# Causal masking in the row-maximum pass: a masked reduction on the Vector engine in place of an accumulated mask matmul

A Trainium2 kernel in raw Bass, reviewed for correctness before it was run.

## The reference

~~~python
import numpy as np
import jax
import jax.numpy as jnp
def _softmax(x, axis=-1):
    return jax.nn.softmax(x, axis=axis)
def _gelu(x):
    return jax.nn.gelu(x, approximate=True)
def _silu(x):
    return jax.nn.silu(x)
def _sigmoid(x):
    return jax.nn.sigmoid(x)
def _layernorm(x, axis=-1, eps=1e-05):
    m = jnp.mean(x, axis=axis, keepdims=True)
    v = jnp.var(x, axis=axis, keepdims=True)
    return (x - m) / jnp.sqrt(v + eps)
def _scatter_add(tgt, idx, src, axis=0):
    return tgt.at[idx].add(src)
def _segment_sum(src, seg, n):
    return jax.ops.segment_sum(src, seg, n)
kernel_name = 'mk_seq_preln_d1_jaxref_r4_4aedbe'
def setup_inputs(seed: int=0):
    np.random.seed(seed)
    _w = jnp.asarray
    def _L0_attn_setup():
        import jax, jax.numpy as jnp
        import numpy as np
        N_EMBD = 256
        N_HEAD = 16
        HEAD_DIM = N_EMBD // N_HEAD
        KV_RANK = 64
        Q_RANK = 128
        ROPE_DIM = 32
        B, T = (2, 512)
        EPS = 1e-06
        def _rope_tables(T, dim):
            inv_freq = 1.0 / 10000.0 ** (np.arange(0, dim, 2, dtype=np.float32) / dim)
            t = np.arange(T, dtype=np.float32)
            freqs = np.outer(t, inv_freq)
            emb = np.concatenate([freqs, freqs], -1)
            return (jnp.asarray(np.cos(emb)), jnp.asarray(np.sin(emb)))
        def _apply_rope(x, cos, sin):
            d2 = x.shape[-1] // 2
            x1, x2 = (x[..., :d2], x[..., d2:])
            rot = jnp.concatenate([-x2, x1], axis=-1)
            return x * cos[None, None, :, :] + rot * sin[None, None, :, :]
        key = jax.random.key(seed)
        ks = jax.random.split(key, 10)
        def w(k, fan_in, fan_out):
            return jax.random.normal(k, (fan_in, fan_out), dtype=jnp.float32) * fan_in ** (-0.5)
        return {'x': jax.random.normal(ks[0], (B, T, N_EMBD), dtype=jnp.float32), 'W_kv': w(ks[1], N_EMBD, KV_RANK), 'g_kv': jnp.ones((KV_RANK,), dtype=jnp.float32), 'W_kdec': w(ks[2], KV_RANK, N_HEAD * HEAD_DIM), 'W_vdec': w(ks[3], KV_RANK, N_HEAD * HEAD_DIM), 'W_q': w(ks[4], N_EMBD, Q_RANK), 'W_qdec': w(ks[5], Q_RANK, N_HEAD * HEAD_DIM), 'W_krope': w(ks[6], N_EMBD, N_HEAD * ROPE_DIM), 'W_qrope': w(ks[7], Q_RANK, N_HEAD * ROPE_DIM), 'W_o': w(ks[8], N_HEAD * HEAD_DIM, N_EMBD)}
    _L0_attn_in = _L0_attn_setup()
    def _L0_ffn_setup():
        import jax, jax.numpy as jnp
        import numpy as np
        DIM = 256
        HIDDEN = 768
        SCALE = 1.0 / 127.0
        def _dequant(w_int, dtype):
            return w_int.astype(dtype) * jnp.asarray(SCALE, dtype)
        key = jax.random.key(seed)
        k_x, k_g, k_u, k_d = jax.random.split(key, 4)
        x = jax.random.normal(k_x, (4, 512, DIM), dtype=jnp.float32)
        w_gate = jax.random.randint(k_g, (HIDDEN, DIM), -127, 128, dtype=jnp.int32)
        w_up = jax.random.randint(k_u, (HIDDEN, DIM), -127, 128, dtype=jnp.int32)
        w_down = jax.random.randint(k_d, (DIM, HIDDEN), -127, 128, dtype=jnp.int32)
        return {'x': x, 'w_gate': w_gate, 'w_up': w_up, 'w_down': w_down}
    _L0_ffn_in = _L0_ffn_setup()
    _d = {'L0_attn_x': _L0_attn_in['x'], 'L0_attn_W_kv': _L0_attn_in['W_kv'], 'L0_attn_g_kv': _L0_attn_in['g_kv'], 'L0_attn_W_kdec': _L0_attn_in['W_kdec'], 'L0_attn_W_vdec': _L0_attn_in['W_vdec'], 'L0_attn_W_q': _L0_attn_in['W_q'], 'L0_attn_W_qdec': _L0_attn_in['W_qdec'], 'L0_attn_W_krope': _L0_attn_in['W_krope'], 'L0_attn_W_qrope': _L0_attn_in['W_qrope'], 'L0_attn_W_o': _L0_attn_in['W_o'], 'L0_ffn_w_gate': _L0_ffn_in['w_gate'], 'L0_ffn_w_up': _L0_ffn_in['w_up'], 'L0_ffn_w_down': _L0_ffn_in['w_down']}
    _x0 = _d['L0_attn_x']
    _d['L0_attn_x'] = jax.random.normal(jax.random.fold_in(jax.random.key(seed), 1), (2, 2048, 256), dtype=_x0.dtype)
    del _x0
    return _d
def reference(L0_attn_x, L0_attn_W_kv, L0_attn_g_kv, L0_attn_W_kdec, L0_attn_W_vdec, L0_attn_W_q, L0_attn_W_qdec, L0_attn_W_krope, L0_attn_W_qrope, L0_attn_W_o, L0_ffn_w_gate, L0_ffn_w_up, L0_ffn_w_down):
    def _L0_attn_ref(x, W_kv, g_kv, W_kdec, W_vdec, W_q, W_qdec, W_krope, W_qrope, W_o):
        import jax, jax.numpy as jnp
        import numpy as np
        N_EMBD = 256
        N_HEAD = 16
        HEAD_DIM = N_EMBD // N_HEAD
        KV_RANK = 64
        Q_RANK = 128
        ROPE_DIM = 32
        B, T = (2, 512)
        EPS = 1e-06
        def _rope_tables(T, dim):
            inv_freq = 1.0 / 10000.0 ** (np.arange(0, dim, 2, dtype=np.float32) / dim)
            t = np.arange(T, dtype=np.float32)
            freqs = np.outer(t, inv_freq)
            emb = np.concatenate([freqs, freqs], -1)
            return (jnp.asarray(np.cos(emb)), jnp.asarray(np.sin(emb)))
        def _apply_rope(x, cos, sin):
            d2 = x.shape[-1] // 2
            x1, x2 = (x[..., :d2], x[..., d2:])
            rot = jnp.concatenate([-x2, x1], axis=-1)
            return x * cos[None, None, :, :] + rot * sin[None, None, :, :]
        Bx, Tx, C = x.shape
        kv_c = x @ W_kv
        kv_c = kv_c * jax.lax.rsqrt(jnp.mean(kv_c * kv_c, axis=-1, keepdims=True) + EPS) * g_kv
        q_c = x @ W_q
        def heads(y, d):
            return y.reshape(Bx, Tx, N_HEAD, d).transpose(0, 2, 1, 3)
        k_content = heads(kv_c @ W_kdec, HEAD_DIM)
        v = heads(kv_c @ W_vdec, HEAD_DIM)
        q_content = heads(q_c @ W_qdec, HEAD_DIM)
        k_rope = heads(x @ W_krope, ROPE_DIM)
        q_rope = heads(q_c @ W_qrope, ROPE_DIM)
        cos, sin = _rope_tables(Tx, ROPE_DIM)
        q_rope = _apply_rope(q_rope, cos, sin)
        k_rope = _apply_rope(k_rope, cos, sin)
        q = jnp.concatenate([q_content, q_rope], axis=-1)
        k = jnp.concatenate([k_content, k_rope], axis=-1)
        scale = 1.0 / jnp.sqrt(jnp.float32(q.shape[-1]))
        scores = jnp.einsum('bhqd,bhkd->bhqk', q, k) * scale
        causal = jnp.tril(jnp.ones((Tx, Tx), dtype=bool))
        scores = jnp.where(causal[None, None], scores, jnp.float32(-jnp.inf))
        attn = jax.nn.softmax(scores, axis=-1)
        out = jnp.einsum('bhqk,bhkd->bhqd', attn, v)
        out = out.transpose(0, 2, 1, 3).reshape(Bx, Tx, N_HEAD * HEAD_DIM)
        return out @ W_o
    def _L0_ffn_ref(x, w_gate, w_up, w_down):
        import jax, jax.numpy as jnp
        import numpy as np
        DIM = 256
        HIDDEN = 768
        SCALE = 1.0 / 127.0
        def _dequant(w_int, dtype):
            return w_int.astype(dtype) * jnp.asarray(SCALE, dtype)
        wg = _dequant(w_gate, x.dtype)
        wu = _dequant(w_up, x.dtype)
        wd = _dequant(w_down, x.dtype)
        gate = jnp.einsum('bsd,hd->bsh', x, wg)
        up = jnp.einsum('bsd,hd->bsh', x, wu)
        h = jax.nn.silu(gate) * up
        return jnp.einsum('bsh,dh->bsd', h, wd)
    x = L0_attn_x
    x = x + _L0_attn_ref(_layernorm(x, axis=-1), L0_attn_W_kv, L0_attn_g_kv, L0_attn_W_kdec, L0_attn_W_vdec, L0_attn_W_q, L0_attn_W_qdec, L0_attn_W_krope, L0_attn_W_qrope, L0_attn_W_o)
    x = x + _L0_ffn_ref(_layernorm(x, axis=-1), L0_ffn_w_gate, L0_ffn_w_up, L0_ffn_w_down)
    return x
_drawn_inputs = setup_inputs
def setup_inputs(seed=0):
    import zlib
    import numpy as np
    out = dict(_drawn_inputs(seed))
    spreads = {'L0_attn_g_kv': (1.0, 0.2)}
    factors = {}
    for name, (base, spread) in spreads.items():
        noise = np.random.default_rng([zlib.crc32(name.encode()), seed]).standard_normal(out[name].shape)
        drawn = base * np.exp(spread * noise) if base else spread * noise
        out[name] = jnp.asarray(drawn.astype(out[name].dtype))
    for name, factor in factors.items():
        out[name] = (out[name] * factor).astype(out[name].dtype)
    return out
~~~

## The kernel before

This version passed the check below.

Parts that the change does not touch are left out, as marked.

~~~python
from contextlib import ExitStack
import concourse.bass as bass
from concourse import mybir
F32 = mybir.dt.float32
F32R = mybir.dt.float32r
BF16 = mybir.dt.bfloat16
I32 = mybir.dt.int32
ALU = mybir.AluOpType
ACT = mybir.ActivationFunctionType
AX = mybir.AxisListType
P = 128
B, T, C = 2, 2048, 256
TPB = T // P
NT = B * TPB
H, HD, RD = 16, 16, 32
QD = HD + RD
SL = 64
G = 4
NG = H // G
QB = 512
NQ = T // QB
HID = 768
SCALE = 1.0 / 127.0
LN_EPS = 1e-5
RMS_EPS = 1e-6
SM = float(QD) ** -0.5
VW = 17
EARLY, SKIP, EVERY, LATE = 8, 4, 2, 38
class Engine:
    def __init__(self, sem):
# ... lines 31 to 34 left out
        self.only = set()
        self.branch = None
    def wait(self, *tokens):
        flat = [t for tok in tokens if tok is not None for t in (tok if isinstance(tok[0], tuple) else (tok,))]
        for tok in flat:
            sem, value = tok
            if self.seen.get(id(sem), 0) < value:
                self.seen[id(sem)] = value
                self.todo.append(lambda e, s=sem, v=value: e.wait_ge(s, v))
    def op(self, fn, *tokens, inc=True, only=False):
        self.wait(*tokens)
        if only:
            self.todo.append(fn)
            self.only.add(len(self.todo) - 1)
            return (self.sem, self.count)
        if inc:
            self.count += 1
            self.todo.append(lambda e: fn(e).then_inc(self.sem, 1))
        else:
            self.todo.append(fn)
        return (self.sem, self.count)
    def dma(self, out, in_, done, *tokens):
        self.wait(*tokens)
        sem, n = done
        n[0] += 16
        self.todo.append(lambda e: e.dma_start(out, in_).then_inc(sem, 16))
        return (sem, n[0])
    def run(self, e):
        at, flag = self.branch or (len(self.todo), None)
        for f in self.todo[:at]:
            f(e)
        if self.branch:
            value = e.value_load(flag, min_val=0, max_val=1)
            with e.If(value):
                for f in self.todo[at:]:
                    f(e)
            with e.Else():
                for i, f in enumerate(self.todo[at:]):
                    if at + i not in self.only:
                        f(e)
def build(nc, x, W_kv, g_kv, W_kdec, W_vdec, W_q, W_qdec, W_krope, W_qrope, W_o, wgT, wuT, wdT, cosd, sind, identd,
          maskd, qs, ks, aos, out):
    with ExitStack() as ctx:
        def sem(name):
            return ctx.enter_context(nc.semaphore(name))
        def dsem(name):
            return (sem(name), [0])
        pe, act, dve, pool, sp = (Engine(sem("s_" + n)) for n in ("pe", "act", "dve", "pool", "sp"))
        def sb(c, name, shape, dt=F32):
            return c.enter_context(nc.sbuf_tensor(name, shape, dt))
        ps = ctx.enter_context(nc.psum_tensor("ps", [P, 8, 512], F32))
        ident = sb(ctx, "ident", [P, P])
        identb = sb(ctx, "identb", [P, P], BF16)
        maskb = sb(ctx, "maskb", [P, P], BF16)
        negh = sb(ctx, "negh", [P, 1])
        flag = sb(ctx, "flag", [1, 1], I32)
        WH = sb(ctx, "WH", [P, 3, 1536], F32R)
        V = sb(ctx, "V", [P, NT, H, VW])
        tk = sb(ctx, "tk", [P, 2, 4, G * SL])
        tq = sb(ctx, "tq", [P, 2, 4, G * SL])
        d_c = dsem("d_c")
        d_m = dsem("d_mask")
        identb_ok = []
        ident_in = sp.dma(ident[:, :], identd, d_c)
        negh_ok = pool.op(lambda e: e.memset(negh[:, :], -0.5))
        vone_ok = pool.op(lambda e: e.memset(V[:, :, :, HD:VW], 1.0))
        def rsqrt(dst, src, ready):
            return pool.op(lambda e: e.tensor_tensor(dst, src, negh[:, :], ALU.pow), ready, negh_ok)
        def pe_split(dst, terms, *tokens, low=None):
            hh = [(ah, bh, False) for ah, al, bh, bl in terms]
            la = [(al, bh, low == "a") for ah, al, bh, bl in terms]
            lb = [(ah, bl, low == "b") for ah, al, bh, bl in terms]
            pairs = hh + (la + lb if low == "a" else lb + la)
            for i, (x, y, only) in enumerate(pairs):
                done = pe.op(lambda e, i=i, x=x, y=y: e.matmul(dst, x, y, start=i == 0, stop=i == len(pairs) - 1),
                             *tokens, inc=i == len(pairs) - 1, only=only)
            return done
        def phase1():
            c = ExitStack()
            qt = sb(c, "qt", [P, 3, H, SL])
            kt = sb(c, "kt", [P, 3, H, SL])
            WX = sb(c, "WX", [P, 2, 704])
            WKV = sb(c, "WKV", [P, 512])
            WQ = sb(c, "WQ", [P, 768])
            WXh, WXl = sb(c, "WXh", [P, 2, 704], F32R), sb(c, "WXl", [P, 2, 704], F32R)
            WKVh, WKVl = sb(c, "WKVh", [P, 512], F32R), sb(c, "WKVl", [64, 512], F32R)
            WQh, WQl = sb(c, "WQh", [P, 768], F32R), sb(c, "WQl", [P, 768], F32R)
            gk = sb(c, "gk", [64, 1])
            cos = sb(c, "cos", [P, TPB, RD])
            sin = sb(c, "sin", [P, TPB, RD])
            NB = 5
            xs = sb(c, "xs", [P, 4, C])
            xn = sb(c, "xn", [P, NB, C])
            st = sb(c, "st", [P, NB, 16])
            xTh = sb(c, "xTh", [P, NB, 2, P], F32R)
            xTl = sb(c, "xTl", [P, NB, 2, P], F32R)
            kq = sb(c, "kq", [P, NB, 192])
            kqTh = sb(c, "kqTh", [P, NB, 2, P], F32R)
            kqTl = sb(c, "kqTl", [P, NB, P], F32R)
            sq = sb(c, "sq", [P, 64])
            t1 = sb(c, "t1", [P, 2, 2, 512])
            t2 = sb(c, "t2", [P, 2, 2, 512])
            dx = [dsem(f"d_x{i}") for i in range(4)]
            x_in = [None] * 4
            def load_x(t):
                x_in[t % 4] = sp.dma(xs[:, t % 4, :], x[t * P:(t + 1) * P, :], dx[t % 4], free.get(("xs", t % 4)))
            dw = [dsem(f"d_w{i}") for i in range(3)]
            free = {}
            load_x(0)
            for dst, src in ((WX[:, :, 0:64], W_kv), (WX[:, :, 64:192], W_q), (WX[:, :, 192:704], W_krope)):
                wx_in = sp.dma(dst, src.rearrange("(k p) n -> p k n", p=P), dw[0])
            load_x(1)
            for dst, src in ((cos, cosd), (sin, sind)):
                table_in = sp.dma(dst[:, :, :], src.rearrange("(t p) n -> p t n", p=P), dw[1])
            load_x(2)
            for dst, src in ((gk[:, :], g_kv.rearrange("(p a) -> p a", a=1)),
                             (WKV[0:64, 0:256], W_kdec), (WKV[0:64, 256:512], W_vdec),
                             (WKV[64:P, 0:256], W_kdec), (WKV[64:P, 256:512], W_vdec),
                             (WQ[:, 0:256], W_qdec), (WQ[:, 256:768], W_qrope)):
                w_in = sp.dma(dst, src, dw[2])
            load_x(3)
            mask_in = sp.dma(maskb[:, :], maskd, d_m)
            split_ok = {}
            def splits():
                for name, w, hi, lo, ready in (("x", WX[:, :, :], WXh[:, :, :], WXl[:, :, :], wx_in),
                                               ("kv", WKV[:, :], WKVh[:, :], WKVl[:, :], w_in),
                                               ("q", WQ[:, :], WQh[:, :], WQl[:, :], w_in)):
                    a = act.op(lambda e, hi=hi, w=w: e.activation(hi, w, ACT.Copy), ready)
                    split_ok[name] = dve.op(lambda e, hi=hi, lo=lo, w=w: e.tensor_tensor(
                        lo, w[0:lo.shape[0]], hi[0:lo.shape[0]].bitcast(F32), ALU.subtract), a)
                    yield
                identb_ok.append(act.op(lambda e: e.activation(identb[:, :], ident[:, :], ACT.Copy),
                                        ident_in, mask_in))
            gap_ok = None
            for n in range(3):
                pool.op(lambda e, n=n: e.memset(qt[:, n, :, QD:SL], 0.0))
                pool.op(lambda e, n=n: e.memset(kt[:, n, :, QD:QD + 1], 1.0))
                gap_ok = pool.op(lambda e, n=n: e.memset(kt[:, n, :, QD + 1:SL], 0.0))
            wi = sb(c, "wi", [P, 1536], I32)
            wm = sb(c, "wm", [P, 4])
            dwi = dsem("d_wi")
            def ffn_weights():
                a = None
                for j, src in enumerate((wgT, wuT, wdT)):
                    w = sp.dma(wi[:, :].rearrange("p (k n) -> p k n", k=(2, 2, 6)[j]),
                               src.rearrange("(k p) n -> p k n", p=P), dwi, a)
                    yield
                    yield
                    a = act.op(lambda e, j=j: e.activation(WH[:, j, :], wi[:, :], ACT.Copy), w)
                    b_ = dve.op(lambda e, j=j: e.tensor_reduce(wm[:, j:j + 1], wi[:, :], AX.X, ALU.max,
                                                               apply_absolute_value=True), w)
                    a = (a, b_)
                    yield
                b_ = dve.op(lambda e: e.tensor_reduce(wm[:, 3:4], wm[:, 0:3], AX.X, ALU.max), b_)
                tr = pe.op(lambda e: e.transpose(ps[0:1, 1, 256:384], wm[:, 3:4], ident[:, :]), b_, ident_in,
                           free.get("b1"))
                a = dve.op(lambda e: e.tensor_reduce(wm[0:1, 1:2], ps[0:1, 1, 256:384], AX.X, ALU.max), tr)
                free["b1"] = a
                flag_ok.append(dve.op(lambda e: e.tensor_scalar(flag[:, :], wm[0:1, 1:2], 256.0, None, ALU.is_gt), a))
                yield
            dq = [dsem(f"d_q{i}") for i in range(3)]
            def tile(t):
                n, n3 = t % NB, t % 3
                b3 = t % 2
                def rope(j, bank, ready, dst, name):
                    y = ps[:, bank, :].rearrange("p (h d) -> p h d", h=H)
# ... lines 201 to 205 left out
                    dve.op(lambda e: e.tensor_tensor(u1, y, cb, ALU.mult), ready, table_in, free.get(("t", b3, j)),
                           inc=False)
                    dve.op(lambda e: e.tensor_tensor(u2[:, :, 0:16], y[:, :, 16:32], sa, ALU.mult), inc=False)
                    a = dve.op(lambda e: e.tensor_tensor(u2[:, :, 16:32], y[:, :, 0:16], sc, ALU.mult))
                    free[name] = a
                    a = pool.op(lambda e: e.tensor_tensor(dst[:, n3, :, 0:RD], u1, u2, ALU.add), a,
                                free.get(("kqt", n3)))
                    free[("t", b3, j)] = a
# ... lines 214 to 219 left out
                a = dve.op(lambda e: e.bn_aggr(s[:, 6:8], s[:, 0:6]), a)
                a = dve.op(lambda e: e.tensor_scalar(s[:, 8:9], s[:, 7:8], LN_EPS, None, ALU.add), a)
                r = rsqrt(s[:, 9:10], s[:, 8:9], a)
                yield
                a = dve.op(lambda e: e.scalar_tensor_tensor(out=s[:, 13:14], in0=s[:, 6:7], scalar=-1.0,
                                                            in1=s[:, 9:10], op0=ALU.mult, op1=ALU.mult), r)
                xn_ok = act.op(lambda e: e.activation(xn[:, n, :], xs[:, t % 4, :], ACT.Identity, bias=s[:, 13:14],
                                                      scale=s[:, 9:10]), a, free.get(("xn", n)))
                free[("xs", t % 4)] = xn_ok
                yield
                for k in range(2):
                    tr = pe.op(lambda e, k=k: e.transpose(ps[:, 0, k * P:(k + 1) * P],
                                                          xn[:, n, k * P:(k + 1) * P], ident[:, :]),
                               xn_ok, ident_in, free.get("b0"), inc=k == 1)
                free[("xn", n)] = tr
                xh = act.op(lambda e: e.activation(xTh[:, n, :, :].rearrange("p k t -> p (k t)"), ps[:, 0, 0:256],
                                                   ACT.Copy), tr, free.get(("xT", n)))
                xT_ok = dve.op(lambda e: e.tensor_tensor(xTl[:, n, :, :].rearrange("p k t -> p (k t)"),
                                                         ps[:, 0, 0:256],
# ... lines 239 to 242 left out
                p1 = pe_split(ps[:, 2, 0:256], [(xTh[:, n, k, :], xTl[:, n, k, :], WXh[:, k, 0:256], WXl[:, k, 0:256])
                                                for k in range(2)], xT_ok, split_ok["x"], free.get("b2"))
                kr = 3 if b3 else 7
                pk = pe_split(ps[:, kr, :], [(xTh[:, n, k, :], xTl[:, n, k, :], WXh[:, k, 192:704],
                                              WXl[:, k, 192:704]) for k in range(2)], free.get(("b", kr)))
                free[("xT", n)] = pk
                a = act.op(lambda e: e.activation(sq[:, :], ps[:, 2, 0:64], ACT.Square, accum_out=s[:, 10:11]),
                           p1, free.get("sq"))
                free["sq"] = a
                kq_ok = act.op(lambda e: e.activation(kq[:, n, :], ps[:, 2, 0:192], ACT.Copy), p1, free.get(("kq", n)))
                free["b2"] = kq_ok
                a = dve.op(lambda e: e.tensor_scalar(s[:, 11:12], s[:, 10:11], 1.0 / 64.0, RMS_EPS,
                                                     ALU.mult, ALU.add), kq_ok)
                r = rsqrt(s[:, 12:13], s[:, 11:12], a)
                yield
                k_done = rope(0, kr, pk, kt, ("b", kr))
                kvn = act.op(lambda e: e.activation(kq[:, n, 0:64], kq[:, n, 0:64], ACT.Copy, scale=s[:, 12:13]),
                             r, kq_ok)
                free[("st", n)] = kvn
                yield
                pe.op(lambda e: e.transpose(ps[:, 1, P:2 * P], kq[:, n, 64:192], ident[:, :]), kq_ok, free.get("b1"),
                      inc=False)
                tr = pe.op(lambda e: e.transpose(ps[0:64, 1, 0:P], kq[:, n, 0:64], ident[:, :]), kvn)
                free[("kq", n)] = tr
                qh = act.op(lambda e: e.activation(kqTh[:, n, 1, :], ps[:, 1, P:2 * P], ACT.Copy),
                            tr, free.get(("kqT", n)))
                kvh = act.op(lambda e: e.activation(kqTh[0:64, n, 0, :], ps[0:64, 1, 0:P], ACT.Copy,
                                                    scale=gk[:, 0:1]), w_in)
                qT_ok = dve.op(lambda e: e.tensor_tensor(kqTl[:, n, :], ps[:, 1, P:2 * P],
# ... lines 272 to 276 left out
                yield
                pe.op(lambda e: e.matmul(ps[:, 4, :], kqTh[:, n, 0, :], WKVh[:, :], start=True, stop=False),
                      kvT_ok, split_ok["kv"], free.get("b4"), inc=False)
                p_kv = pe.op(lambda e: e.matmul(ps[:, 4, :], kqTh[0:64, n, 0, :], WKVl[:, :], start=False, stop=True))
# ... lines 281 to 315 left out
        NU = len(units)
        def load(u):
# ... lines 318 to 320 left out
            for dst, src in ((tk, ks), (tq, qs)):
                loaded[u] = sp.dma(dst[:, u % 2, :, :], src[rows, g * G * SL:(g + 1) * G * SL]
                                   .rearrange("(t p) n -> p t n", p=P), dk[u % 2], turned.get(u - 2),
                                   *[stored[t] for t in range(t0, t0 + 4)])
        def staggered(gens):
            live = []
            gens = list(gens)
            while gens or live:
                if gens:
                    live.append(gens.pop(0))
                for g in list(live):
                    if next(g, "end") == "end":
                        live.remove(g)
        c, banks = phase1()
        c.close()
        for e in (act, dve, pool):
            e.wait(*[(o.sem, o.count) for o in (pe, act, dve, pool)])
        def list_of(a, b):
            return [a, b, a, b, a, a, b, a, b, a]
        def attention_and_ffn():
            NS = 4
            Pt = sb(ctx, "Pt", [P, 4, 2, QB])
            Os = sb(ctx, "Os", [P, QB])
            y = sb(ctx, "y", [P, 4, C])
            ao = sb(ctx, "ao", [P, 2, 4, G * HD])
            KT = sb(ctx, "KT", [P, 2, G, T], F32R)
            QA = sb(ctx, "QA", [P, NS, G, QB], F32R)
            QL = sb(ctx, "QL", [P, NS, 2, QB], F32R)
            mx = sb(ctx, "mx", [P, 2, 4, G, 4])
            nm = sb(ctx, "nm", [P, 2, 4 * G])
            nmT = sb(ctx, "nmT", [4 * G, 2, P], F32R)
            rc = sb(ctx, "rc", [P, 2, 4, G])
            dm = [dsem(f"d_m{i}") for i in range(2)]
            da = [dsem(f"d_a{i}") for i in range(2)]
            dd = [dsem(f"d_d{i}") for i in range(2)]
# ... lines 356 to 358 left out
            free["O"] = dve.op(lambda e: e.memset(ps[:, 4, :], 0.0))
            kready, qready, mready, mdone, aodone = {}, {}, {}, {}, {}
            ring = [0]
            begun_main = []
            def aux():
                ring[0] += 1
                bank = 5 + ring[0] % 3 if begun_main else (0, 1, 2, 7, 5, 3, 6)[(ring[0] - 1) % 7]
                return bank, free.get(("ax", bank))
            def turn(u):
                b, g, q = units[u]
                s, gs = u % NS, (b * NG + g) % 2
                cols = slice(q * QB, (q + 1) * QB)
                halves = ((slice(0, 64), slice(64, 128)), (slice(64, 128), slice(0, 64)))
                for hp in range(2):
                    for w, src in ((0, tk), (1, tq)):
                        bank, bank_free = aux()
                        for r in range(4):
                            tr = pe.op(lambda e, r=r, hp=hp, src=src, bank=bank: e.transpose(
                                ps[:, bank, r * P:(r + 1) * P], src[:, u % 2, r, hp * P:(hp + 1) * P], ident[:, :]),
                                loaded[u], bank_free, inc=r == 3)
                        turned[u] = tr
                        if w == 0:
                            for hh, (own, other) in enumerate(halves):
                                hi = act.op(lambda e, hh=hh, own=own, bank=bank, hp=hp: e.activation(
                                    KT[own, gs, 2 * hp + hh, cols], ps[own, bank, :], ACT.Copy),
                                    tr, free.get(("KT", gs)))
                                lo = dve.op(lambda e, hh=hh, own=own, other=other, bank=bank, hp=hp: e.tensor_tensor(
                                    KT[other, gs, 2 * hp + hh, cols], ps[own, bank, :],
                                    KT[own, gs, 2 * hp + hh, cols].bitcast(F32), ALU.subtract),
                                    hi, free.get(("KT", gs)))
                            kready[(b, g, q)] = lo
                        else:
                            for hh, (own, other) in enumerate(halves):
                                hi = act.op(lambda e, hh=hh, own=own, bank=bank, hp=hp: e.activation(
                                    QA[own, s, 2 * hp + hh, :], ps[own, bank, :], ACT.Copy),
                                    tr, free.get(("Q", s)))
                                lo = dve.op(lambda e, hh=hh, own=own, bank=bank, hp=hp: e.tensor_tensor(
                                    QL[own, s, hp, :], ps[own, bank, :], QA[own, s, 2 * hp + hh, :].bitcast(F32),
                                    ALU.subtract), hi, free.get(("Q", s)))
                        free[("ax", bank)] = lo
                        yield 3
                for hh, (own, other) in enumerate(halves):
                    dup = sp.dma(QA[other, s, hh:G:2, :].bitcast(F32), QA[own, s, hh:G:2, :].bitcast(F32), dd[u % 2],
                                 hi, free.get(("Q", s)))
                qready[u] = (dup, lo)
                if u + 2 < NU:
                    load(u + 2)
            def maxima(u):
                b, g, q = units[u]
                s, gs = u % NS, (b * NG + g) % 2
                for r in range(4):
                    for h in range(G):
                        for ch in range(q + 1):
                            bank, bank_free = aux()
                            n = QB if ch < q else (r + 1) * P
                            nn = max(n, 256)
                            mm = pe.op(lambda e, h=h, bank=bank, ch=ch, nn=nn, r=r: e.matmul(
                                ps[:, bank, 0:nn], QA[:, s, h, r * P:(r + 1) * P],
                                KT[:, gs, h, ch * QB:ch * QB + nn], start=True, stop=ch < q),
                                qready[u], kready[(b, g, q)], bank_free, inc=ch < q)
                            if ch == q:
                                mm = pe.op(lambda e, bank=bank, n=n: e.matmul(
                                    ps[:, bank, n - P:n], identb[:, :], maskb[:, :], start=False, stop=True),
                                    identb_ok[0])
                            a = dve.op(lambda e, bank=bank, n=n, r=r, h=h, ch=ch: e.tensor_reduce(
                                mx[:, u % 2, r, h, ch:ch + 1], ps[:, bank, 0:n], AX.X, ALU.max), mm)
                            free[("ax", bank)] = a
                            yield 1
                a = dve.op(lambda e: e.tensor_reduce(nm[:, u % 2, :].rearrange("p (r h) -> p r h", r=4),
                                                     mx[:, u % 2, :, :, 0:q + 1], AX.X, ALU.max, negate=True),
                           a, free.get(("nm", u % 2)))
                yield 1
                yield 1
                bank, bank_free = aux()
                tr = pe.op(lambda e: e.transpose(ps[0:16, bank, 0:P], nm[:, u % 2, :], ident[:, :]), a, bank_free)
                free[("nm", u % 2)] = tr
                a = act.op(lambda e: e.activation(nmT[:, u % 2, :], ps[0:16, bank, 0:P], ACT.Copy), tr,
                           free.get(("nmT", u % 2)))
                free[("ax", bank)] = a
                for r in range(4):
                    for hh, row in ((0, 48), (1, 112)):
                        mready[u] = sp.dma(
                            QA[row:row + 1, s, hh:G:2, r * P:(r + 1) * P].bitcast(F32),
                            nmT[4 * r + hh:4 * r + G:2, u % 2, :].bitcast(F32), dm[u % 2], a)
                free[("nmT", u % 2)] = mready[u]
                yield 1
            def scores(u, kt, hp, slot):
                b, g, q = units[u]
                s, gs = u % NS, (b * NG + g) % 2
                c0 = max(0, kt - 4 * q) * P
                m0 = min(c0, QB - 256)
                for hh in range(2):
                    h = 2 * hp + hh
                    own = slice(64 * hh, 64 * hh + 64)
                    pe.op(lambda e, h=h: e.matmul(
                        ps[:, h, m0:QB], KT[:, gs, h, kt * P:(kt + 1) * P], QA[:, s, h, m0:QB],
                        start=True, stop=False),
                        mready[u], qready[u], kready[(b, g, q)], free.get(("S", hp)), inc=False)
                    mm = pe.op(lambda e, h=h, own=own: e.matmul(
                        ps[:, h, m0:QB], KT[own, gs, h, kt * P:(kt + 1) * P], QL[own, s, hp, m0:QB],
                        start=False, stop=True), inc=hh == 1)
                    if hh == 0:
                        slot((QB - m0) / QB)
                i = (2 * kt + hp) % 4
                ex = act.op(lambda e, i=i: e.activation(Pt[:, i, :, c0:QB], ps[:, 2 * hp:2 * hp + 2, c0:QB],
                                                        ACT.Exp, scale=SM), mm, free.get(("P", i)))
                free[("S", hp)] = ex
                if kt >= 4 * q:
                    ex = pool.op(lambda e, i=i: e.affine_select(
                        out=Pt[:, i, :, c0:c0 + P], in_=Pt[:, i, :, c0:c0 + P], compare_op=ALU.is_ge, fill=0.0,
                        base=0, pattern=[[0, 2], [1, P]], channel_multiplier=-1), ex)
                slot((QB - m0) / QB)
                return ex
            def values(u, kt, ready):
                b, g, q = units[u]
                c0 = max(0, kt - 4 * q) * P
                t = b * TPB + kt
                for hp in range(2):
                    i = (2 * kt + hp) % 4
                    for hh in range(2):
                        j = 2 * hp + hh
                        mm = pe.op(lambda e, i=i, hh=hh, j=j: e.matmul(
                            ps[32 * j:32 * j + VW, 4, c0:QB], V[:, t, g * G + j, :], Pt[:, i, hh, c0:QB],
                            start=kt == 0, stop=kt == 4 * q + 3, tile_position=(0, 32 * j)),
                            ready[0], ready[1], free.get("O"), inc=hh == 1)
                    free[("P", i)] = mm
                return mm
            def main(u, slot):
                b, g, q = units[u]
                nk = 4 * q + 4
                pend = None
                for kt in range(nk):
                    ready = [scores(u, kt, hp, slot) for hp in range(2)]
# ... lines 492 to 498 left out
                if q == NQ - 1:
                    free[("KT", (b * NG + g) % 2)] = last
                o_ok = dve.op(lambda e: e.tensor_copy(Os[:, :], ps[:, 4, :]), last, free.get("Os"))
                free["O"] = o_ok
                return o_ok
            def finish(u, o_ok):
                b, g, q = units[u]
                bank, bank_free = aux()
                for r in range(4):
                    tr = pe.op(lambda e, r=r: e.transpose(ps[:, bank, r * P:(r + 1) * P],
                                                          Os[:, r * P:(r + 1) * P], ident[:, :]),
                               o_ok, bank_free, inc=r == 3)
                free["Os"] = tr
                y = ps[:, bank, :].rearrange("p (n d) -> p n d", d=32)
# ... lines 513 to 517 left out
                free[("ax", bank)] = a
                rows = slice((b * NQ + q) * QB, (b * NQ + q + 1) * QB)
                free[("ao", u % 2)] = sp.dma(
                    aos[rows, g * G * HD:(g + 1) * G * HD].rearrange("(r p) n -> p r n", p=P),
                    ao[:, u % 2, :, :], da[u % 2], a)
                aodone[u] = free[("ao", u % 2)]
            def flat(t, dt, at, *shape):
                v = t.rearrange("p a b c -> p (a b c)" if len(t.shape) == 4 else "p a b -> p (a b)")
                n = 1
                for k in shape:
                    n *= k
                v = v[:, at:at + n]
                v = v if dt == v.dtype else v.bitcast(dt)
                if len(shape) == 2:
                    return v.rearrange("p (a b) -> p a b", a=shape[0])
# ... lines 533 to 539 left out
            WO = [w.rearrange("p (k n) -> p k n", k=2) for w in (WOh, WOl)]
            WL = flat(QA[:, 0:3, :, :], F32R, 0, 3, 1536)
# ... lines 542 to 552 left out
            WGU = [[w[:, j, :].rearrange("p (k n) -> p k n", k=2) for j in range(2)] for w in (WH, WL)]
            WD = [w[:, 2, :].rearrange("p (k n) -> p k n", k=6) for w in (WH, WL)]
# ... lines 555 to 690 left out
            def stage(begin):
                if begin and begun[0] < NT:
                    live.append(attn_out(begun[0]))
                    begun[0] += 1
                for g in list(live):
# ... lines 696 to 700 left out
            def background():
                yield from turn(0)
                for u in range(NU):
                    if u + 1 < NU:
                        while not may_turn(u + 1):
                            yield None
                        yield from turn(u + 1)
                    yield from maxima(u)
# ... lines 709 to 711 left out
            def advance():
                got = next(bg, None)
                if got is not None:
                    bg_cost[0] += got
                return got is not None
            while state["prep"] < 1:
                advance()
# ... lines 719 to 721 left out
            def target():
                n, m = divmod(done[0], 180)
                points = lead if n else ((0, 12), (15, 50), *lead[2:])
                for (m0, c0), (m1, c1) in zip(points, points[1:]):
                    if m < m1:
# ... lines 727 to 745 left out
            for u in range(NU):
                while state["prep"] <= u or u < 2 and bg_cost[0] < base + (20, 60)[u]:
                    advance()
                if u == 0:
                    begun_main.append(True)
                    for hp in range(2):
                        free[("S", hp)] = (free[("ax", 2 * hp)], free[("ax", 2 * hp + 1)])
# ... lines 753 to 755 left out
                state["main"] = u + 1
                prev.append([u, o_ok, 3])
            while live:
                stage(False)
            last = mdone[NU - 1]
            free[("ax", 0)] = free[("ax", 1)] = free[("S", 0)]
            free[("ax", 2)] = free[("ax", 3)] = free[("S", 1)]
            free[("ax", 4)] = free["O"]
            for name, n in (("sg", 3), ("hf", 3), ("hT", 2), ("ot", 4)):
                for i in range(n):
                    free[(name, i)] = last
            pe.wait(flag_ok[0], wl_ok[0])
            pe.branch = (len(pe.todo), flag[0:1, 0:1])
            step = 0
            for blk in range(NT // 4 + 1):
                for g in list_of(ffn(blk) if blk < NT // 4 else iter(()), down(blk - 1) if blk else iter(())):
                    next(g, None)
                    if step == 0:
                        finish(*prev.pop(0)[0:2])
                    stage(5 * begun[0] - LATE <= 2 * step)
                    step += 1
            sp.wait(*outs)
        attention_and_ffn()
        block = ctx.enter_context(nc.Block())
        for name, eng in (("tensor", pe), ("scalar", act), ("vector", dve), ("gpsimd", pool), ("sync", sp)):
            getter = {"tensor": block.tensor, "scalar": block.scalar, "vector": block.vector,
                      "gpsimd": block.gpsimd, "sync": block.sync}[name]
            @getter
            def _(e, eng=eng):
                eng.run(e)
def kernel(**inputs):
    import numpy as np
    import concourse.bacc as bacc
    from concourse.bass_utils import run_bass_kernel_spmd
    a = {k: np.ascontiguousarray(v) for k, v in inputs.items()}
    inv_freq = 1.0 / 10000.0 ** (np.arange(0, RD, 2, dtype=np.float32) / RD)
    freqs = np.outer(np.arange(T, dtype=np.float32), inv_freq)
    emb = np.concatenate([freqs, freqs], -1)
    cos = np.cos(emb).astype(np.float32)
    sin = np.sin(emb).astype(np.float32)
    sin = np.concatenate([-sin[:, 0:RD // 2], sin[:, RD // 2:RD]], -1)
    i = np.arange(P)
    mask = np.where(i[None, :] > i[:, None], np.float32(-1e30), np.float32(0.0)).astype(mybir.dt.np(BF16))
    arrays = {
        "x": a["L0_attn_x"].reshape(B * T, C),
        "W_kv": a["L0_attn_W_kv"], "g_kv": a["L0_attn_g_kv"], "W_kdec": a["L0_attn_W_kdec"],
        "W_vdec": a["L0_attn_W_vdec"], "W_q": a["L0_attn_W_q"], "W_qdec": a["L0_attn_W_qdec"],
        "W_krope": a["L0_attn_W_krope"], "W_qrope": a["L0_attn_W_qrope"], "W_o": a["L0_attn_W_o"],
        "wgT": np.ascontiguousarray(a["L0_ffn_w_gate"].T), "wuT": np.ascontiguousarray(a["L0_ffn_w_up"].T),
        "wdT": np.ascontiguousarray(a["L0_ffn_w_down"].T),
        "cosd": cos, "sind": np.ascontiguousarray(sin), "identd": np.eye(P, dtype=np.float32), "maskd": mask,
    }
    nc = bacc.Bacc("TRN2", target_bir_lowering=False, num_devices=1)
    feeds, args = {}, []
    for name, arr in arrays.items():
        feeds[name + "_dram"] = arr
        args.append(nc.dram_tensor(name + "_dram", arr.shape, mybir.dt.from_np(arr.dtype), kind="ExternalInput").ap())
    qs = nc.dram_tensor("q_scratch", (B * T, H * SL), F32, kind="Internal").ap()
    ks = nc.dram_tensor("k_scratch", (B * T, H * SL), F32, kind="Internal").ap()
    aos = nc.dram_tensor("a_scratch", (B * T, C), F32, kind="Internal").ap()
    o = nc.dram_tensor("out_dram", (B * T, C), F32, kind="ExternalOutput").ap()
    build(nc, *args, qs, ks, aos, o)
    r = run_bass_kernel_spmd(nc, [feeds], core_ids=[0])
    return r.results[0]["out_dram"].reshape(B, T, C)
~~~

## The change

The pass that finds each query row's score maximum used a second, bfloat16 matmul (identity times mask) to push the diagonal block's future keys to -1e30 before the Vector engine reduced the bank. This version drops that matmul. The Vector engine adds a wider [128, 512] mask and takes the maximum in one `tensor_tensor_reduce`, writing the masked scores back into the PSUM bank and the maximum into `mx`. That takes one matmul per diagonal chunk off TensorE and removes the bfloat16 identity and its conversion on ScalarE.

~~~diff
--- before.py
+++ after.py
@@ -83,19 +83,18 @@
         def sb(c, name, shape, dt=F32):
             return c.enter_context(nc.sbuf_tensor(name, shape, dt))
         ps = ctx.enter_context(nc.psum_tensor("ps", [P, 8, 512], F32))
         ident = sb(ctx, "ident", [P, P])
-        identb = sb(ctx, "identb", [P, P], BF16)
-        maskb = sb(ctx, "maskb", [P, P], BF16)
+        mask = sb(ctx, "mask", [P, QB], BF16)
         negh = sb(ctx, "negh", [P, 1])
         flag = sb(ctx, "flag", [1, 1], I32)
         WH = sb(ctx, "WH", [P, 3, 1536], F32R)
         V = sb(ctx, "V", [P, NT, H, VW])
         tk = sb(ctx, "tk", [P, 2, 4, G * SL])
         tq = sb(ctx, "tq", [P, 2, 4, G * SL])
         d_c = dsem("d_c")
         d_m = dsem("d_mask")
-        identb_ok = []
+        mask_in = []
         ident_in = sp.dma(ident[:, :], identd, d_c)
         negh_ok = pool.op(lambda e: e.memset(negh[:, :], -0.5))
         vone_ok = pool.op(lambda e: e.memset(V[:, :, :, HD:VW], 1.0))
         def rsqrt(dst, src, ready):
@@ -152,9 +151,9 @@
                              (WKV[64:P, 0:256], W_kdec), (WKV[64:P, 256:512], W_vdec),
                              (WQ[:, 0:256], W_qdec), (WQ[:, 256:768], W_qrope)):
                 w_in = sp.dma(dst, src, dw[2])
             load_x(3)
-            mask_in = sp.dma(maskb[:, :], maskd, d_m)
+            mask_in.append(sp.dma(mask[:, :], maskd, d_m))
             split_ok = {}
             def splits():
                 for name, w, hi, lo, ready in (("x", WX[:, :, :], WXh[:, :, :], WXl[:, :, :], wx_in),
                                                ("kv", WKV[:, :], WKVh[:, :], WKVl[:, :], w_in),
@@ -162,10 +161,8 @@
                     a = act.op(lambda e, hi=hi, w=w: e.activation(hi, w, ACT.Copy), ready)
                     split_ok[name] = dve.op(lambda e, hi=hi, lo=lo, w=w: e.tensor_tensor(
                         lo, w[0:lo.shape[0]], hi[0:lo.shape[0]].bitcast(F32), ALU.subtract), a)
                     yield
-                identb_ok.append(act.op(lambda e: e.activation(identb[:, :], ident[:, :], ACT.Copy),
-                                        ident_in, mask_in))
             gap_ok = None
             for n in range(3):
                 pool.op(lambda e, n=n: e.memset(qt[:, n, :, QD:SL], 0.0))
                 pool.op(lambda e, n=n: e.memset(kt[:, n, :, QD:QD + 1], 1.0))
@@ -413,16 +410,18 @@
                             n = QB if ch < q else (r + 1) * P
                             nn = max(n, 256)
                             mm = pe.op(lambda e, h=h, bank=bank, ch=ch, nn=nn, r=r: e.matmul(
                                 ps[:, bank, 0:nn], QA[:, s, h, r * P:(r + 1) * P],
-                                KT[:, gs, h, ch * QB:ch * QB + nn], start=True, stop=ch < q),
-                                qready[u], kready[(b, g, q)], bank_free, inc=ch < q)
-                            if ch == q:
-                                mm = pe.op(lambda e, bank=bank, n=n: e.matmul(
-                                    ps[:, bank, n - P:n], identb[:, :], maskb[:, :], start=False, stop=True),
-                                    identb_ok[0])
-                            a = dve.op(lambda e, bank=bank, n=n, r=r, h=h, ch=ch: e.tensor_reduce(
-                                mx[:, u % 2, r, h, ch:ch + 1], ps[:, bank, 0:n], AX.X, ALU.max), mm)
+                                KT[:, gs, h, ch * QB:ch * QB + nn], start=True, stop=True),
+                                qready[u], kready[(b, g, q)], bank_free)
+                            top = mx[:, u % 2, r, h, ch:ch + 1]
+                            if ch < q:
+                                a = dve.op(lambda e, bank=bank, top=top: e.tensor_reduce(
+                                    top, ps[:, bank, :], AX.X, ALU.max), mm)
+                            else:
+                                a = dve.op(lambda e, bank=bank, n=n, top=top: e.tensor_tensor_reduce(
+                                    ps[:, bank, 0:n], ps[:, bank, 0:n], mask[:, QB - n:QB], 1.0, -3e38,
+                                    ALU.add, ALU.max, top), mm, mask_in[0])
                             free[("ax", bank)] = a
                             yield 1
                 a = dve.op(lambda e: e.tensor_reduce(nm[:, u % 2, :].rearrange("p (r h) -> p r h", r=4),
                                                      mx[:, u % 2, :, :, 0:q + 1], AX.X, ALU.max, negate=True),
@@ -794,9 +793,10 @@
     cos = np.cos(emb).astype(np.float32)
     sin = np.sin(emb).astype(np.float32)
     sin = np.concatenate([-sin[:, 0:RD // 2], sin[:, RD // 2:RD]], -1)
     i = np.arange(P)
-    mask = np.where(i[None, :] > i[:, None], np.float32(-1e30), np.float32(0.0)).astype(mybir.dt.np(BF16))
+    mask = np.zeros((P, QB), mybir.dt.np(BF16))
+    mask[:, QB - P:] = np.where(i[None, :] > i[:, None], -1e30, 0.0)
     arrays = {
         "x": a["L0_attn_x"].reshape(B * T, C),
         "W_kv": a["L0_attn_W_kv"], "g_kv": a["L0_attn_g_kv"], "W_kdec": a["L0_attn_W_kdec"],
         "W_vdec": a["L0_attn_W_vdec"], "W_q": a["L0_attn_W_q"], "W_qdec": a["L0_attn_W_qdec"],
~~~

## The check

The check is the build for the chip, then a run in the instruction-level simulator with its race detector on. The run must end, and the outputs must be finite and agree with the reference within bounds. The ways it can end:

A. it passes
B. a data race: two accesses to the same memory (SBUF, PSUM or DRAM) that nothing orders, a PSUM bank conflict among them
C. a semaphore race: a wait that different increments can meet, or an increment or clear that is not ordered with a wait and can change what the wait sees
D. deadlock or hang: instructions wait on each other for ever, whether the build finds the cycle, the simulator stops, or the run times out
E. NaN or inf turns up in an output or on the way
F. wrong values: finite, but they differ from the reference by more than the check allows
G. a read of memory that was never written or still holds another tile's data, or an access out of bounds
H. the build refuses the kernel: no space, an operand or instruction that the hardware rules do not allow, or a check of the builder such as low-precision accumulation
I. the chip stops the program with an error

## The review, before the run

**Instruction form (least trust).** The call is `e.tensor_tensor_reduce(ps[:, bank, 0:n], ps[:, bank, 0:n], mask[:, QB - n:QB], 1.0, -3e38, ALU.add, ALU.max, top)`. Its positional order reads as out, in0, in1, scale, initial value, elementwise op, reduce op, accumulator. No shown line uses this builder elsewhere, so neither the order nor acceptance of a max accumulator can be confirmed from the code.

The operands are legal by the known rules. Only one tensor input is in PSUM, which respects the limit in the Trainium skill's "PSUM — Partial Sum Buffer". The PSUM output is float32, the mask is bfloat16 in SBUF, and `top` is a float32 [128, 1] slice. Output and input are the identical pattern, not a partial overlap, and a PSUM operand rules out the two-port mode.

**SBUF space.** `identb` and `maskb` took 256 + 256 bytes per partition; `mask` takes 1024, so 512 more.
- Persistent tensors now total about 71,200 bytes: `V` 34,816, `WH` 18,432, `tk` and `tq` 16,384, `mask` 1,024, `ident` 512, and the small ones.
- The shown attention tensors add 141,056: `KT` 65,536, `QA` 32,768, `Pt` and `QL` 16,384 each, `y` 4,096, and the rest.
- The sum is about 212,290 against about 212,800, which leaves about 500 bytes.
- Hidden lines could hold a small tensor. The visible `sb` calls form one block that ends before the semaphores, and the FFN buffers appear as `flat` views. It is tight but appears to fit.
- Phase 1 totals about 186 KB, which is safe.

**Mask contents.** The host array is zero except its last 128 columns, which hold -1e30 where column > row. For n = 128(r+1), the slice `QB - n:QB` aligns those columns with score columns n-128 to n. That is the diagonal block for r = 0..3. At r = 0 the matmul writes 256 columns and only 128 are read, as before. `maskd` and `mask` are both [128, 512] bfloat16.

**Mask ordering.** SP writes `mask` once on its own semaphore `d_m`. Every masked reduction passes `mask_in[0]`, a wait for 16. `mask` lives in `ctx`, so phase 1's closing cannot recycle its bytes. `mask_in` is now the list in `build`, and phase 1 only appends to it, so the closure resolves and the list is filled before `maxima` runs.

**PSUM banks.** PE writes the bank and DVE waits on `mm`, which now increments in both branches. Every chunk still produces exactly one PE increment. DVE now also writes the bank, but `free[("ax", bank)] = a` is that same instruction's completion. Every shown next user takes it as `bank_free`, and the hand-over to `("S", hp)` copies it. Bank 4 is never in the ring. The next matmul uses `start=True`, so the masked values are not accumulated onto.

**Accumulation flags.** `start=True, stop=True` on a single matmul is correct now that no second matmul follows.

**Lost waits.** PE no longer waits on `identb_ok[0]`. That was an early ACT count, and it guarded only `identb` and `maskb`. The first transposes still carry `ident_in` directly. `splits()` ends on the same fourth `next` as before, so the stagger is unchanged.

**Deadlock.** Every token refers to work emitted earlier. The mask load is queued on SP after `load_x(3)`, which has no release to wait for. The `yield 1` costs are unchanged, so background pacing stays the same.

**`mx` and the final reduce.** All columns 0..q are written for each r and h. The final reduction waits on the last DVE token, which covers the earlier in-order ones. Lambdas bind `top`, `n` and `bank` by default argument.

**Numerics.** Score + 0 is exact and score - 1e30 is finite. The seed -3e38 is within float32 and lies below every masked value. The diagonal is always unmasked, so each maximum is a real score, the same as before.

Chances: A 80%, B 2%, C 1%, D 1%, E 1%, F 4%, G 1%, H 9%, I 1%.

Forecast: A.

## The result

The version passed the check.

## Why

The run shows that the build accepts the new instruction and that no race, hang, bad read or wrong value was found. The reasons below come from reading the code.

**Bank hand-over.** Per diagonal chunk, PE writes `ps[:, bank, 0:nn]`, then DVE reads and rewrites `0:n` of the same bank. The matmul no longer passes `inc=ch < q`, so it always increments, and the reduction waits on that count through `mm`. DVE's completion becomes `free[("ax", bank)] = a`, which the bank's next shown user takes as `bank_free`, or through `free[("S", hp)]` for banks 0 to 3 when the main pass begins. `Engine.op` with `inc=False` returns the current count unchanged. Keeping `inc=ch < q` after deleting the mask matmul would therefore have handed DVE a token for older PE work, and the read would race with the matmul (not run).

**Flags.** `start=True, stop=True` makes a one-matmul group. Each shown matmul that can be the next to write the bank starts with `start=True`, so it overwrites the masked scores that DVE leaves there and does not add to them.

**Mask load.** `mask_in.append(sp.dma(mask[:, :], maskd, d_m))` fills the list in `build` before `maxima` is traced, and each masked reduction waits on `mask_in[0]`. No other shown transfer uses semaphore `d_m`. Keeping a local `mask_in = ...` in `phase1` would have left the outer list empty, so `mask_in[0]` would fail while the kernel is being constructed (not run). Without the token, no shown line waits on `d_m` before the DVE read.

**Lifetime and space.** `mask` belongs to `ctx`, so `c.close()` does not release it. It adds 512 bytes per partition net. By their shapes the shown tensors come to about 212,230 bytes against about 212,800 usable, and the build accepted the layout. The exact margin depends on allocator padding and on the lines left out.

**Alignment.** For `n = (r + 1) * P`, `mask[:, QB - n:QB]` places the triangular last 128 columns on score columns n-128 to n, and zeros before them. At `r = 0` the matmul writes 256 columns, but only 128 are reduced.

**Operands.** One tensor input is in PSUM and the other, `mask`, is in SBUF. Putting both in PSUM would break the rule of at most one PSUM tensor input that the review cites.

**Numbers.** Allowed scores gain exact zero, future ones become about -1e30, and the seed -3e38 lies below both. The diagonal key is always allowed, so every maximum is a real score.

**What the result does not settle.** The maximum is only a shift. It enters the scores through row 48 or 112 of `QA` against the ones column of `kt`, before `ACT.Exp`. The causal cut in the values is made separately by `affine_select` on `Pt`. Softmax does not change under such a shift in exact arithmetic, so a moderately wrong maximum could still pass. For example, `mask[:, 0:n]` would be all zeros for `r` below 3 and would let future keys raise the maximum, perhaps without failing (not run). The pass is therefore weak evidence for the alignment, and the index arithmetic carries that point. The scale and seed are better tested, since, in the argument order that the review reads, exchanging them would multiply scores by -3e38 and should overflow (not run).

## On a chip

The simulator pass leaves open how the chip times an operation that also writes its accumulator: the Trainium skill ("VectorE: DVE Perf Modes") describes it as two instructions, and `then_inc` on it must cover the accumulator's write to `mx`. DVE now writes the PSUM bank as well as reading it, and the same semaphore tokens in the code keep PE away. Nothing shown was run on a chip, and no timing is shown that says whether the change is faster.

## The review in hindsight

The forecast was right. The step that decided it was following the completion token: "PE writes the bank and DVE waits on `mm`, which now increments in both branches." Removing the matmul that used to carry the increment is where this edit could most easily have gone wrong. The review checked that line and the release `free[("ax", bank)] = a` together.

The space count was also worth doing. The shown tensors leave only about 500 to 600 bytes, depending on padding, and the review said that hidden lines could change that. Naming the instruction form as the place of least trust was fair, since no shown line uses that builder elsewhere; the build accepted it, and the matching output agrees with the argument order as the review read it.

One gap is real. The numerics paragraph argues that each maximum is unchanged, but does not note that the maximum only shifts the exponent, while `affine_select` does the causal masking of the values. That makes a wrong-value failure less likely than a bad mask would suggest, and makes a pass weaker proof of the mask's alignment. The code showed it in `scores`.

## What to carry to other kernels

When an instruction at the end of a chain is deleted, check which one carried the semaphore increment and the closing flag, and that both moved to the instruction that is now last. When an engine that only read a PSUM bank starts to write it too, check that the bank's release token covers that instruction and that the next matmul there starts a fresh group. Keep at most one tensor input of a Vector instruction in PSUM. Where a changed value only shifts a softmax, check its indices by hand, because agreement of the output says little about them.
